# A change to a kernel

A Trainium2 kernel in raw Bass. Each change is traced through the code before it is run; then its result is given, and at the end why.

## The inputs

From the reference program:

~~~python
kernel_name = 'mk_gnn_resnorm_d2_gnn_r8_30dd6c'
~~~

The reference program's inputs, by name, type and shape:

~~~text
x: float32 [6250, 128]
src: int32 [106250]
dst: int32 [106250]
edge_attr_3: float32 [106250, 3]
edge_type_4: int32 [106250]
edge_weight: float32 [106250]
L0_gnn_W_up0: float32 [32, 32]
L0_gnn_W_up1: float32 [32, 32]
L0_gnn_mlp_w0: float32 [8, 64]
L0_gnn_mlp_b0: float32 [64]
L0_gnn_mlp_w1: float32 [64, 64]
L0_gnn_mlp_b1: float32 [64]
L0_gnn_mlp_w2: float32 [64, 128]
L0_gnn_mlp_b2: float32 [128]
L0_gnn_W_out0: float32 [64, 32]
L0_gnn_W_out1: float32 [64, 32]
L1_gnn_W1: float32 [4, 256, 128]
L1_gnn_b1: float32 [4, 128]
L1_gnn_W2: float32 [4, 128, 128]
L1_gnn_b2: float32 [4, 128]
L1_gnn_attn_w: float32 [4, 256]
L1_gnn_attn_b: float32 [4]
L1_gnn_w_ih: float32 [384, 128]
L1_gnn_w_hh: float32 [384, 128]
L1_gnn_b_ih: float32 [384]
L1_gnn_b_hh: float32 [384]
L1_gnn_ln_gamma: float32 [128]
L1_gnn_ln_beta: float32 [128]
~~~

## The kernel

This version passes the check below. Parts that the changes do not touch are left out, as marked.

~~~python
import concourse.bass as bass
from concourse import mybir
from concourse.alu_op_type import AluOpType as ALU
from contextlib import ExitStack
P = 128
N = 6250
E = 106250
H = 128
MUL = 32
NB = 8
T = 4
WIN = 32
TPS = 8
PPS = TPS // 2
SLOTS = 4
STEPS = -(-E // (P * TPS))
TILES = STEPS * TPS
LTILES = TILES + 2 * TPS
NT = -(-N // P)
NP = NT * P
NACC = NP + 16
NACC0 = NP + P
GRP = 7
NG = NT // GRP
PW = H + 1
# ... lines 26 to 28 left out
HALF = P * TPS // 2
# ... lines 30 to 35 left out
def spread(ap, at, n):
    ap = ap.unsqueeze(at)
    shape = list(ap.shape)
    shape[at] = n
    return ap.to_broadcast(shape)
# ... lines 41 to 49 left out
class Mem:
    def __init__(self, nc, ctx):
        self.nc, self.ctx = nc, ctx
    def sb(self, name, shape, dt=f32):
        return self.ctx.enter_context(self.nc.sbuf_tensor(name, shape, dt))
    def ps(self, name, shape, dt=f32):
        return self.ctx.enter_context(self.nc.psum_tensor(name, shape, dt))
# ... lines 57 to 60 left out
def build(nc, a, out):
    top = ExitStack()
    with top:
        m = Mem(nc, top)
        k = dict(
# ... lines 66 to 77 left out
        dram = dict(
            emb=nc.dram_tensor("emb_d", [STEPS + 3, 2 * NB, HALF], f32).ap(),
            node0=nc.dram_tensor("node0_d", [NP, H], f32).ap(),
            p_idx=nc.dram_tensor("p_idx_d", [P, LTILES], u32).ap(),
            q_idx=nc.dram_tensor("q_idx_d", [P, LTILES], u32).ap(),
            key_row=nc.dram_tensor("key_row_d", [STEPS + 2, TPS * P], bf16).ap(),
            x1=nc.dram_tensor("x1_d", [NP, H], f32).ap(),
            x1_t=nc.dram_tensor("x1_t_d", [P, NP], f32).ap(),
            p_tab=nc.dram_tensor("p_tab_d", [NP * T, PW], f32).ap(),
            q_tab=nc.dram_tensor("q_tab_d", [NACC * T, PW], f32).ap(),
        )
        later = update_weights(nc, m)
        with ExitStack() as until_edges1:
# ... lines 91 to 97 stand in the diff
        k["acc_s"] = m.sb("acc_s", [P, NACC])
        edges1(nc, k, dram)
        leftover1(nc, k, dram)
        update(nc, k, dram, later, out)
def layer0_weights(nc, m):
    return dict(
        w0=m.sb("w0", [2 * NB, P]), b0=m.sb("b0", [P, 1]),
        w1=m.sb("w1", [P, P]), b1=m.sb("b1", [P, 1]),
        w2=m.sb("w2", [P, 2 * P]),
        b2=m.sb("b2", [3, 4 * P], bf16), ones=m.sb("ones", [3, P], bf16),
        y=m.sb("y", [P, TILES, 3]),
        dloc=m.sb("dloc0", [P, LTILES]), left=m.sb("left0", [P, LTILES]),
    )
def between_weights(nc, m):
    return dict(
        out_a=m.sb("out_a", [P, MUL]), out_b=m.sb("out_b", [P, MUL]), att=m.sb("att", [P, 2, T]),
        att_b=m.sb("att_b", [P, T]), w_p=m.sb("w_p", [P, T, PW]), w_q=m.sb("w_q", [P, T, PW]),
        bias_q=m.sb("bias_q", [P, T, PW]),
# ... lines 116 to 122 stand in the diff
def load_later(e, a, w, sem):
    pairs = []
    for c in range(3):
        rows = slice(MUL * c, MUL * (c + 1))
        pairs += [(w["out_a"][rows, :], a["W_out1"][MUL:2 * MUL, :]), (w["out_b"][rows, :], a["W_out1"][0:MUL, :])]
    pairs += [(w["out_a"][3 * MUL:P, :], a["W_out0"][0:MUL, :]), (w["out_b"][3 * MUL:P, :], a["W_out0"][MUL:2 * MUL, :])]
    for part, tab in enumerate((w["w_p"], w["w_q"])):
        rows = slice(H * part, H * (part + 1))
# ... lines 131 to 140 stand in the diff
def split3(e, own, src, hi, mid, lo, rest):
    own.then(e.tensor_copy(hi, src))
    own.then(e.tensor_tensor(rest, src, hi, ALU.subtract))
    own.then(e.tensor_copy(mid, rest))
    own.then(e.tensor_tensor(rest, rest, mid, ALU.subtract))
    own.then(e.tensor_copy(lo, rest))
def prepare(nc, a, k, dram, w):
    with ExitStack() as ctx:
        m = Mem(nc, ctx)
        acc = k["acc"]
# ... lines 151 to 157 left out
        spans = [slice(lo * HALF, hi * HALF) for lo, hi in ((0, SPC // 2), (SPC // 2, SPC))]
# ... lines 159 to 163 left out
        p_idx, q_idx = src_i[:].bitcast(u32), dst_i[:].bitcast(u32)
        n_hit, one = m.sb("n_hit", [P, 2]), m.sb("one", [P, 1])
        norm2 = m.sb("norm2", [P, TILES])
        rows, row = STEPS + 2, TPS * P
        dst_r, type_r = (acc[0:rows, n * row:(n + 1) * row] for n in range(2))
        start_r = acc[0:rows, 2 * row:2 * row + PPS]
        key_r = acc[0:rows, 2 * row + PPS:2 * row + PPS + row // 2].bitcast(bf16)
# ... lines 171 to 175 left out
        x_in = m.sb("x_in", [P, 2, GRP, H])
        x_t = m.sb("x_t", [P, GRP * P])
        tab = m.sb("tab", [P, GRP, H])
        ps_t = m.ps("ps_t", [P, 8, P])
        ps_m = m.ps("ps_m", [P, 8, P])
        ps_n = m.ps("ps_n", [1, 2])
# ... lines 182 to 184 left out
        clear_ok, up_clear, w_clear, gate = (m.sem(n) for n in ("clear_ok", "up_clear", "w_clear", "gate"))
# ... lines 186 to 190 left out
        with nc.Block() as block:
            @block.sync
            def _(e):
                for q in range(ECH):
                    e.dma_start(emb[NB * q:NB * q + NB, :],
                                a["length"][q:q + 1, :].to_broadcast([NB, cols])).then_inc(ld_len, 16)
                e.dma_start(dst_i[:], a["dst"]).then_inc(ld_edge, 16)
                e.dma_start(start_i[:], a["start"].to_broadcast([P, LTILES // 2])).then_inc(ld_edge, 16)
# ... lines 199 to 207 left out
                for half in range(2):
# ... lines 209 to 211 left out
                    e.dma_start(w["w2"][lo:hi, P * half:P * (half + 1)], a["mlp_w2"]).then_inc(ld_w, 16)
                    e.dma_start(w["b0"][lo:hi, :], a["mlp_b0"]).then_inc(ld_w, 16)
                    e.dma_start(w["b1"][lo:hi, :], a["mlp_b1"]).then_inc(ld_w, 16)
                e.dma_start(b2f[:], a["mlp_b2"].to_broadcast([3, P])).then_inc(ld_b2, 16)
# ... lines 216 to 224 left out
                for s in range(3):
                    e.dma_start(dram["emb"][STEPS + s], k["zero"][0:2 * NB, :]).then_inc(stored, 16)
                e.wait_ge(row_ok, 1)
                e.dma_start(dram["key_row"], key_r).then_inc(row_st, 16)
                e.wait_ge(idx_ok, 2)
                e.dma_start(dram["p_idx"], p_idx).then_inc(stored, 16)
                e.dma_start(dram["q_idx"], q_idx).then_inc(stored, 16)
                e.wait_ge(split_ok, 1)
                for r, part in enumerate((b2_hi, b2_mid, b2_lo)):
                    for tile in range(4):
                        e.dma_start(w["b2"][r:r + 1, P * tile:P * (tile + 1)], part[r:r + 1, :])\
# ... lines 236 to 240 left out
            def _(e):
# ... lines 242 to 246 left out
                def node_table(g):
# ... lines 248 to 253 left out
                    e.activation(tab[:], ps_m[:, 0:GRP, :], ACT.Copy, scale=float(MUL) ** -0.5)\
                        .then_inc(tab_ok, 1)
                node_table(0)
                with e.Fori(1, EARLY) as g:
                    node_table(g)
                e.wait_ge(g_own, 3)
                for n, span in enumerate(spans):
                    e.wait_ge(clip_ok, n + 1)
                    e.activation(emb[:, span], emb[:, span], ACT.Square, bias=centre[:], scale=float(NB - 1))\
                        .then_inc(s_own, 1)
                    e.wait_ge(s_own, n + 1)
                    e.activation(emb[:, span], emb[:, span], ACT.Exp, scale=-0.5).then_inc(exp_ok, 1)
                e.wait_ge(norm_ok, 1)
                e.activation(norm2[:], norm2[:], ACT.Sqrt).then_inc(root_ok, 1)
                with e.Fori(EARLY, NG) as g:
                    node_table(g)
            @block.gpsimd
            def _(e):
                own = Own(e, g_own)
                e.memset(w_up[:], 0.0).then_inc(up_clear, 1)
                own.then(e.memset(k["ident"][:], 0.0))
                own.then(e.affine_select(out=k["ident"][:], in_=k["ident"][:], compare_op=ALU.not_equal,
                                         fill=1.0, base=0, pattern=[[-1, P]], channel_multiplier=1))
                own.then(e.iota(centre_i[:], pattern=[[0, 1]], base=0, channel_multiplier=1))
                e.iota(k["part"][:], pattern=[[0, 1]], base=0, channel_multiplier=1,
                       allow_small_or_imprecise_dtypes=True)
                e.iota(k["iota"][:], pattern=[[1, T * P]], base=0, channel_multiplier=0,
                       allow_small_or_imprecise_dtypes=True)
# ... lines 282 to 287 stand in the diff
                def load(g, h):
                    e.dma_start(x_in[:, h], x_g[:, bass.ds(g * GRP, GRP), :]).then_inc(ld_x[h], 16)
                def load_again(g, h):
                    e.wait_ge(tr_ok, g - 1)
                    e.sem_inc(gate, 1)
                    load(g, h)
                def store(g):
                    e.wait_ge(tab_ok, g + 1)
                    e.sem_inc(gate, 1)
                    e.dma_start(node0_g[:, bass.ds(g * GRP, GRP), :], tab[:]).then_inc(tab_st, 16)
                for g in range(2):
                    load(g, g)
                with e.Fori(0, (NG - 3) // 2) as i:
# ... lines 301 to 308 left out
            def _(e):
# ... lines 310 to 312 left out
                own.then(e.tensor_scalar(centre[:], centre_i[:], -1.0, None, ALU.mult))
# ... lines 314 to 318 left out
                own.then(e.tensor_tensor(vec2, vec, vec, ALU.mult))
                e.tensor_reduce(norm2[:], vec2, AX.X, ALU.add).then_inc(norm_ok, 1)
# ... lines 321 to 325 left out
                own.then(e.tensor_tensor(dst_r.rearrange(by_pair, q=PPS), dst_r.bitcast(i32).rearrange(by_pair, q=PPS),
                                         spread(start_r.bitcast(i32), 2, 2 * P), ALU.subtract))
                e.scalar_tensor_tensor(key_r, dst_r, float(T), type_r.bitcast(i32), ALU.mult, ALU.add)\
# ... lines 329 to 331 left out
                pairs = "p (g t) -> p g t"
                own.did(e.scalar_tensor_tensor(p_idx, srcf[:], float(T), k["typef"][:], ALU.mult, ALU.add))
# ... lines 334 to 339 left out
                e.sem_inc(idx_ok, 2)
                for n, span in enumerate(spans):
                    e.wait_ge(exp_ok, n + 1)
                    e.scalar_tensor_tensor(emb[:, span], emb[:, span], float(NB) ** 0.5, mask[:, span],
                                           ALU.mult, ALU.mult).then_inc(emb_ok, 1)
# ... lines 345 to 353 left out
                e.sem_inc(hits_ok, 1)
# ... lines 355 to 361 left out
                e.sem_inc(split_ok, 1)
# ... lines 363 to 387 left out
def start_registers(e, tag):
    return [e.alloc_register(f"{tag}_start{p}") for p in range(PPS)]
def run_starts(e, k, j, regs):
    e.load(regs, k["start"][0:1, bass.ds(j * PPS, PPS)])
    return [e.snap(r, min_val=0, max_val=N) for r in regs]
def gather_loop(e, idx, idx_in, table, buf, landed, used, gate):
    slots = len(landed)
    with e.Fori(0, STEPS // slots) as i:
        for h in range(slots):
            e.wait_ge(idx_in[h], i * 16 + 16)
            e.sem_inc(gate, 1)
            e.wait_ge(used, i * slots + (h + 1))
            e.sem_inc(gate, 1)
            for t in range(TPS):
# ... lines 402 to 404 left out
                ).then_inc(landed[h], 16)
# ... lines 406 to 413 left out
        last = e.matmul(ps_w[:, 2 * t:2 * t + 2, :], h2[:, t * P:(t + 1) * P], w["w2"][:], start=False,
                        stop=t % 2 == 1)
# ... lines 416 to 440 left out
def edges0(nc, a, k, dram, w, later):
    with ExitStack() as ctx:
        m = Mem(nc, ctx)
        idx = m.sb("idx0", [P, SLOTS, TPS], u32)
# ... lines 445 to 451 left out
        ps_a = m.ps("ps_a", [P, 2, 4, P])
        idx_in, emb_in, landed = m.sems("idx_in", SLOTS), m.sems("emb_in", 2), m.sems("landed", SLOTS)
        used, gate, h1_mm, h1_ok, h2_mm, h2_ok, w_mm, half_ok, plain_ok, ws_ok, y_ok, own, sum_mm, acc_own = (
            m.sem(n) for n in ("used", "gate0", "h1_mm", "h1_ok", "h2_mm", "h2_ok", "w_mm", "half_ok", "plain_ok",
# ... lines 456 to 458 left out
        with nc.Block() as block:
            @block.sync
            def _(e):
                def load_idx(j, u):
                    e.dma_start(idx[:, u, :], src_v[:, bass.ds(j * TPS, TPS)]).then_inc(idx_in[u], 16)
# ... lines 464 to 472 left out
                with e.Fori(0, STEPS // SLOTS - 1) as i:
                    for u in range(SLOTS):
                        load_emb(i * SLOTS + u, u % 2)
                        e.wait_ge(landed[u], i * (16 * TPS) + 16 * TPS)
# ... lines 477 to 480 left out
                for h in range(2):
                    e.wait_ge(emb_in[h], 16 * (STEPS // 2 + 2 - h))
# ... lines 483 to 486 left out
            def _(e):
                def silu(out, ps, bias, mm, ok, value):
                    e.wait_ge(mm, value)
                    e.activation(out[:], ps[:], ACT.Silu, bias=bias[:]).then_inc(ok, 1)
# ... lines 491 to 507 left out
            def _(e):
# ... lines 509 to 528 left out
                e.sem_inc(acc_own, 2)
                e.sem_inc(plain_ok, 1)
                with e.Fori(0, STEPS // 2) as i:
                    for h in range(2):
                        e.wait_ge(half_ok, i * 2 + (h + 1))
                        e.wait_ge(acc_own, i * 2 + (h + 1))
# ... lines 535 to 541 left out
                        sums(h, 1).then_inc(sum_mm, 1)
            @block.vector
            def _(e):
# ... lines 545 to 549 left out
                def add(j, h):
                    e.load([reg], k["start"][0:1, bass.ds(j * PPS, 1)])
                    at = acc[:, :, bass.ds(e.snap(reg, min_val=0, max_val=N), P)]
                    e.wait_ge(sum_mm, j + 1)
                    e.wait_ge(acc_own, j + 2)
                    e.tensor_tensor(at, at, ps_a[:, h, 0:2, :], ALU.add).then_inc(acc_own, 1)
                def messages(i, u, before):
                    j, h = i * SLOTS + u, u % 2
                    wt, x, mine = tiles_of(ps_w[:, h]), tiles_of(gx[:, u]), msgs[h]
                    s, v, y = x[:, :, 0, :], x[:, :, 1:4, :], w["y"][:, bass.ds(j * TPS, TPS), :]
                    e.wait_ge(landed[u], i * (16 * TPS) + 16 * TPS)
                    e.wait_ge(w_mm, j + 1)
                    mine.ws_product(e, wt, s).then_inc(ws_ok, 1)
                    mine.w0_product(e, wt, s)
                    mine.vy_product(e, v, y).then_inc(own, 1)
                    mine.w2_product(e, wt, v).then_inc(half_ok, 1)
                    e.wait_ge(own, j * 3 + 1)
                    mine.dot_sum(e, 1).then_inc(own, 1)
                    e.wait_ge(half_ok, j + 1)
                    e.sem_inc(used, 1)
# ... lines 570 to 572 left out
                    mine.dot_sum(e, 2).then_inc(own, 1)
                    e.wait_ge(own, j * 3 + 3)
                    mine.w3_product(e, wt).then_inc(plain_ok, 1)
                    one_hot(j + 1, 1 - h)
                e.sem_inc(used, SLOTS)
# ... lines 578 to 584 left out
                e.wait_ge(acc_own, STEPS + 2)
class Turns:
    def __init__(self, turn, gate):
        self.turn, self.gate = turn, gate
    def length(self, plan):
        return sum(x[0] * self.length(x[1]) if isinstance(x[0], int) else 1 for x in plan)
    def emit(self, e, name, plan, done=0, index=()):
        for x in plan:
# ... lines 593 to 598 left out
            else:
                who, work = x
                if who == name:
                    e.wait_ge(self.turn, done + 1)
                    e.sem_inc(self.gate, 1)
                    work(e, index).then_inc(self.turn, 1)
                done = done + 1
def run_if_left(nc, k, m, layer, plan):
    turns = Turns(m.sem("turn"), m.sem("turn_gate"))
    with nc.Block() as block:
        def part(name):
            def run(e):
                flag = e.alloc_register(f"left{layer}_{name}")
                e.load([flag], k["n_left"][0:1, layer:layer + 1])
                with e.If_ne(flag, 0):
                    if name == "sync":
                        e.sem_inc(turns.turn, 1)
# ... lines 616 to 620 left out
def arrived(e, sem, value, turn_nop):
    e.wait_ge(sem, value)
    e.sem_inc(turn_nop, 1)
    return e.nop()
def gather_all(e, idx, table, buf, sem):
    for t in range(TPS):
        e.indirect_dma_start(out=buf[:, t, :], out_offset=None, in_=table,
                             in_offset=bass.IndirectOffsetOnAxis(ap=idx[:, t:t + 1], axis=0)).then_inc(sem, 16)
def leftover0(nc, a, k, dram, w):
    with ExitStack() as ctx:
        m = Mem(nc, ctx)
        idx, emb = m.sb("idx_l", [P, TPS], u32), m.sb("emb_l", [2 * NB, HALF])
# ... lines 633 to 635 left out
        ps_h, ps_w, ps_a = m.ps("ps_hl", [P, HALF]), m.ps("ps_wl", [P, TPS, H]), m.ps("ps_al", [P, 2, P])
# ... lines 637 to 640 left out
        def load(e, index):
            j, = index
            e.dma_start(emb[:], dram["emb"][bass.ds(j, 1)].rearrange("s r n -> (s r) n")).then_inc(in_l, 16)
            e.dma_start(idx[:], src_v[:, bass.ds(j * TPS, TPS)]).then_inc(in_l, 16)
# ... lines 645 to 667 left out
        def add(e, index):
# ... lines 669 to 683 left out
def leftover1(nc, k, dram):
    with ExitStack() as ctx:
        m = Mem(nc, ctx)
        idx, idx_q = m.sb("idx_r", [P, TPS], u32), m.sb("idx_rq", [P, TPS], u32)
        gp, gq = m.sb("gp_r", [P, TPS, PW]), m.sb("gq_r", [P, TPS, PW])
        hid, score = m.sb("hid_r", [P, TPS, H]), m.sb("score_r", [P, TPS])
        sc_t = m.sb("sc_tr", [P, TPS, T])
        hot, hot_n = m.sb("hot_r", [P, TPS, T * P]), m.sb("hot_nr", [P, TPS, P])
        at_key, at_node = m.sb("at_key", [P, TPS]), m.sb("at_node_r", [P, TPS])
        ps_g, ps_s = m.ps("ps_gr", [P, T * P]), m.ps("ps_sr", [T, P])
        in_r, gather_r, nop = m.sem("in_r"), m.sem("gather_r"), m.sem("nop_r")
        def load(e, index):
            j, = index
            cols = bass.ds(j * TPS, TPS)
            e.dma_start(idx[:], dram["p_idx"][:, cols]).then_inc(in_r, 16)
# ... lines 699 to 724 left out
        def add(e, index):
            at = k["acc"][:, bass.ds(index[1] * (T * P), T * P)]
            at_s = k["acc_s"][0:T, bass.ds(index[1] * P, P)]
# ... lines 728 to 738 left out
def between(nc, a, k, dram, later):
    with ExitStack() as ctx:
# ... lines 741 to 752 left out
        w_clear, w_ok, x_ld, x_used, o_mm, sum_ok, var_ok, root_ok, x1_ok, gate = (
# ... lines 754 to 764 left out
        with nc.Block() as block:
            @block.sync
            def _(e):
                pad = (NACC - NP) * T
                e.dma_start(dram["q_tab"][NP * T:NACC * T, :], k["zero"][0:pad, 0:PW]).then_inc(z_st, 16)
                for s in (*p_st, *q_st, x1_st, xt_st):
                    e.sem_inc(s, 16)
                def store_x1(g):
                    e.wait_ge(x1_ok, g + 1)
                    e.dma_start(x1_g[:, bass.ds(g * GRP, GRP), :], x1[:]).then_inc(x1_st, 16)
                def store_x1_t(g):
                    e.wait_ge(t1_ok, g + 1)
                    e.dma_start(dram["x1_t"][:, bass.ds(g * (GRP * P), GRP * P)], x1_t[:]).then_inc(xt_st, 16)
# ... lines 778 to 796 left out
            def _(e):
                e.memset(w_out[:], 0.0).then_inc(w_clear, 1)
                acc = k["acc"][:, 0:2 * NACC0].rearrange("p (b n) -> p b n", b=2)
                e.sem_inc(o_mm, 1)
                e.sem_inc(x_used, 1)
                def load(g):
                    e.wait_ge(x_used, g + 1)
                    e.sem_inc(gate, 1)
                    e.dma_start(x_in[:], x_g[:, bass.ds(g * GRP, GRP), :]).then_inc(x_ld, 16)
                def copy(g):
                    e.wait_ge(o_mm, g + 1)
                    e.tensor_copy(sums[:], acc[:, :, bass.ds(g * (GRP * P), GRP * P)]).then_inc(sums_ok, 1)
# ... lines 809 to 844 left out
            def _(e):
# ... lines 846 to 868 left out
                for s in (p_ok, q_ok):
                    e.sem_inc(s, 1)
# ... lines 871 to 882 left out
            def _(e):
                e.wait_ge(w_clear, 1)
                for c in range(3):
                    rows, vec = slice(MUL * c, MUL * (c + 1)), slice(MUL + c, MUL + c + 3 * (MUL - 1) + 1, 3)
# ... lines 887 to 892 left out
                e.tensor_copy(w_q[:, :, H], att[:, 1, :]).then_inc(w_ok, 1)
# ... lines 894 to 897 left out
                def residual(g):
# ... lines 899 to 901 left out
                    e.scalar_tensor_tensor(x1[:], ps_o[:, 0:GRP, :], 1.0 / ((2 * MUL) ** 0.5 * 16.0), x_in[:],
                                           ALU.mult, ALU.add).then_inc(sum_ok, 1)
                def statistics(g, tiles):
                    if tiles.start == 0:
                        e.wait_ge(sum_ok, g * 4 + 1)
                        e.sem_inc(x_used, 1)
# ... lines 908 to 911 left out
                def variance(g):
                    e.wait_ge(sum_ok, g * 4 + 2)
                    e.sem_inc(gate_v, 1)
# ... lines 915 to 918 left out
                    e.tensor_scalar(rstd[:], mv[:, :, 1], LN_EPS, None, ALU.add).then_inc(var_ok, 1)
# ... lines 920 to 931 left out
                def clear(g):
                    e.wait_ge(sums_ok, g + 1)
                    e.tensor_copy(acc[:, :, bass.ds(g * (GRP * P), GRP * P)], zeros)
                def receiver(g, t):
                    e.wait_ge(q_mm, g * GRP + (t + 1))
                    for n, piece in enumerate(pieces):
                        if t == piece.start:
                            e.wait_ge(q_st[n], g * 16 + 16)
                    e.tensor_tensor(q_buf[:, t, :].rearrange("p (b n) -> p b n", b=2), ps_q[:, :, 0:2 * PW],
                                    bias, ALU.add).then_inc(q_ok, 1)
# ... lines 942 to 944 left out
                with e.Fori(0, NG - 1) as g:
# ... lines 946 to 950 left out
def norm_stats(e, x, stats, mv, rstd, own, at, var_ok, gate):
    for t in range(GRP):
        last = e.bn_stats(stats[:, t, :], x[:, t, :])
    last.then_inc(own, 1)
    e.wait_ge(own, at + 1)
    e.sem_inc(gate, 1)
    for t in range(GRP):
        last = e.bn_aggr(mv[:, t, :], stats[:, t, :])
    last.then_inc(own, 1)
    e.wait_ge(own, at + 2)
    e.tensor_scalar(rstd[:], mv[:, :, 1], LN_EPS, None, ALU.add).then_inc(var_ok, 1)
def norm_apply(e, x, out, mv, rstd, tiles=slice(0, GRP)):
    for t in range(tiles.start, tiles.stop):
        last = e.tensor_scalar(out[:, t, :], x[:, t, :], mv[:, t, 0:1], rstd[:, t:t + 1],
                               ALU.subtract, ALU.mult)
    return last
def edges1(nc, k, dram):
    with ExitStack() as ctx:
        m = Mem(nc, ctx)
        QT = TPS // 2
        idx = m.sb("idx1", [P, SLOTS, TPS], u32)
        gp = m.sb("gp", [P, SLOTS, TPS, PW])
        win = m.sb("win", [P, 2, PPS, PW])
        key_row = m.sb("key_row", [P, 2, TPS * P], bf16)
        hot = m.sb("hot1", [P, 2, TPS, P])
        hot_n = m.sb("hot_n", [P, 2, TPS, WIN])
# ... lines 977 to 1026 stand in the diff
            @block.gpsimd
            def _(e):
# ... lines 1029 to 1046 stand in the diff
                    for t in range(QT * q, QT * (q + 1)):
                        last = e.matmul(ps_e[:, t, 0:PW], hot_x[:, h, t, :], win[:, h, t // 2, :],
                                        start=True, stop=True)
                    last.then_inc(e_mm, 1)
                e.wait_ge(hx_ok, 1)
                e.wait_ge(win_in[0], 16 * PPS)
                for q in range(2):
                    receivers(0, q)
                with e.Fori(0, STEPS // 2) as i:
                    for h in range(2):
                        e.wait_ge(hx_ok, i * 2 + (h + 2))
                        e.wait_ge(win_in[1 - h], i * (16 * PPS) + 16 * PPS * (1 + h))
                        for q in range(2):
                            e.wait_ge(pre_ok, i * 4 + (2 * h + q + 1))
                            receivers(1 - h, q)
                        e.wait_ge(hot_ok, i * 2 + (h + 1))
                        for q in range(2):
                            e.wait_ge(hid_ok, i * 4 + (2 * h + q + 1))
                            for t in range(QT * q, QT * (q + 1)):
# ... lines 1066 to 1074 stand in the diff
                def rows_hot(h, value):
                    e.wait_ge(row_in[h], value)
                    e.tensor_scalar(hot_x[:, h].rearrange("p t n -> p (t n)"), key_row[:, h, :], k["part"][:], None,
                                    ALU.is_equal).then_inc(hx_ok, 1)
                def one_hot(tiles, h):
                    e.tensor_tensor(hot_n[:, h], spread(k["iota"][:, 0:WIN], 1, TPS),
                                    spread(k["dloc"][:, tiles], 2, WIN), ALU.is_equal)
                    e.tensor_tensor(hot_t[:, h], spread(k["iota"][:, 0:T], 1, TPS),
                                    spread(k["typef"][:, tiles], 2, T), ALU.is_equal)
                    e.tensor_tensor(hot[:, h], spread(k["iota"][:, 0:P], 1, TPS),
                                    spread(k["key"][:, tiles], 2, P), ALU.is_equal).then_inc(hot_ok, 1)
                regs = start_registers(e, "sum1")
                def adds(j, h):
                    starts = run_starts(e, k, j, regs)
# ... lines 1089 to 1099 stand in the diff
                    for q in range(2):
                        mine = slice(QT * q, QT * (q + 1))
                        e.wait_ge(e_mm, j * 2 + (q + 1))
                        e.tensor_tensor(hid[:, h, mine, :], ps_e[:, mine, 0:PW], gp[:, u, mine, :],
                                        ALU.add).then_inc(pre_ok, 1)
                    rows_hot(h, i * (16 * SLOTS // 2) + 16 * (u // 2 + 2))
                    e.wait_ge(pre_ok, j * 2 + 2)
                    e.sem_inc(used, 1)
                    if before:
# ... lines 1109 to 1123 stand in the diff
                    for u in range(SLOTS):
                        edge_rows(i, u, True)
                adds(STEPS - 1, 1)
                for s in (acc_own, score_own):
                    e.wait_ge(s, STEPS * PPS + 1)
def update(nc, k, dram, later, out):
    with ExitStack() as ctx:
        m = Mem(nc, ctx)
        half_n = GRP * P // 2
        w2, b2, w_ih, w_hh, b_ih, b_hh, gamma, beta = (later[n] for n in (
            "w2", "b2", "w_ih", "w_hh", "b_ih", "b_hh", "gamma", "beta"))
        b_rz = m.sb("b_rz", [P, 2])
        x1_t, agg_t = m.sb("x1_tu", [P, 2, half_n]), m.sb("agg_t", [P, 2, half_n])
        r, z, cand, diff, both, new_t = (m.sb(n + "_u", [P, 2, half_n]) for n in (
            "r", "z", "cand", "diff", "both", "new_t"))
        x1, x1_beta, new, mid, y = (m.sb(n + "_u", [P, GRP, H]) for n in ("x1", "x1_beta", "new", "mid", "y"))
        stats, mv, rstd = m.sb("stats_u", [P, GRP, 6]), m.sb("mv_u", [P, GRP, 2]), m.sb("rstd_u", [P, GRP])
        ps_a, ps_n = m.ps("ps_au", [P, 2, 512]), m.ps("ps_nu", [P, 8, P])
        ps_r, ps_z, ps_i, ps_h = (m.ps(f"ps_{n}u", [P, 512])[:, 0:half_n] for n in "rzih")
# ... lines 1143 to 1153 left out
        with nc.Block() as block:
            @block.sync
            def _(e):
                e.sem_inc(xt_used, 2)
                e.sem_inc(x_used, 1)
                with e.Fori(0, NG) as g:
                    rows = bass.ds(g * GRP, GRP)
                    e.wait_ge(xt_used, g * 2 + 2)
                    e.dma_start(x1_t[:], dram["x1_t"][:, bass.ds(g * (GRP * P), GRP * P)]
                                .rearrange("p (b n) -> p b n", b=2)).then_inc(xt_ld, 16)
                    e.wait_ge(x_used, g + 1)
                    e.dma_start(x1[:], x1_g[:, rows, :]).then_inc(x_ld, 16)
            @block.gpsimd
            def _(e):
                def both_sum(g, b):
                    e.wait_ge(tanh_ok, g * 2 + (b + 1))
                    e.tensor_tensor(both[:, b, :], x1_t[:, b, :], cand[:, b, :], ALU.add).then_inc(both_ok, 1)
                def beta_sum(g):
                    e.wait_ge(x_ld, g * 16 + 16)
                    e.wait_ge(res_ok, g + 1)
                    e.tensor_tensor(x1_beta[:], x1[:], spread(beta[:], 1, GRP), ALU.add).then_inc(beta_ok, 1)
                    e.wait_ge(beta_ok, g + 1)
                    e.sem_inc(x_used, 1)
# ... lines 1177 to 1179 left out
                def group(g, norm):
# ... lines 1181 to 1186 left out
                    e.sem_inc(xt_used, 1)
# ... lines 1188 to 1191 left out
                def store(g):
                    e.wait_ge(out_ok, g + 2)
                    e.sem_inc(gate_p, 1)
                    e.dma_start(out_g[:, bass.ds(g * GRP, GRP), :], y[:]).then_inc(out_st, 16)
# ... lines 1196 to 1198 left out
                with e.Fori(1, NG) as g:
# ... lines 1200 to 1205 left out
            def _(e):
                def gates(g, b):
                    for out_s, ps, bias, n in ((r, ps_r, b_rz[:, 0:1], 1), (z, ps_z, b_rz[:, 1:2], 2)):
                        e.wait_ge(gate_mm, g * 8 + (b * 4 + n))
                        e.activation(out_s[:, b, :], ps, ACT.Sigmoid, bias=bias).then_inc(rz_ok, 1)
                    e.wait_ge(cand_ok, g * 2 + (b + 2))
                    e.activation(cand[:, b, :], cand[:, b, :], ACT.Tanh, bias=b_ih[:, 2:3]).then_inc(tanh_ok, 1)
                def sums(g, b):
                    e.wait_ge(a_mm, g * 2 + (b + 1))
                    e.activation(agg_t[:, b, :], ps_a[:, b, 0:half_n], ACT.Copy).then_inc(a_ok, 1)
                def nodes(g):
# ... lines 1217 to 1222 left out
                e.preload_act_table(ACT.Sigmoid)
# ... lines 1224 to 1226 left out
                with e.Fori(0, NG - 1) as g:
                    group(g)
                    sums(g + 1, 0)
                    sums(g + 1, 1)
                    nodes(g)
                group(NG - 1)
                nodes(NG - 1)
            @block.tensor
            def _(e):
                acc = k["acc"][:].rearrange("p (n t) -> p t n", t=T)
                def sums(g):
                    for b in range(2):
# ... lines 1239 to 1245 stand in the diff
                    for b in range(2):
                        e.wait_ge(a_ok, g * 2 + (b + 1))
                        for ps, free, value, parts in (
                                (ps_r, rz_ok, g * 4 + (2 * b + 1), ((agg_t, w_ih, 0), (x1_t, w_hh, 0))),
                                (ps_z, rz_ok, g * 4 + (2 * b + 2), ((agg_t, w_ih, 1), (x1_t, w_hh, 1))),
                                (ps_h, mul_ok, g * 2 + (b + 1), ((x1_t, w_hh, 2),)),
                                (ps_i, cand_ok, g * 2 + (b + 1), ((agg_t, w_ih, 2),))):
                            e.wait_ge(free, value)
                            for s, (x, wt, c) in enumerate(parts):
                                last = e.matmul(ps, wt[:, c * H:(c + 1) * H], x[:, b, :], start=s == 0,
# ... lines 1256 to 1265 left out
                e.sem_inc(rz_ok, 2)
                for s in (mul_ok, cand_ok, out_ok, res_ok, new_used):
                    e.sem_inc(s, 1)
# ... lines 1269 to 1272 left out
                with e.Fori(1, NG - 1) as g:
# ... lines 1274 to 1279 left out
            def _(e):
                NORM = 6
                def candidate(g, b):
                    e.wait_ge(rz_ok, g * 4 + (2 * b + 3))
                    e.wait_ge(gate_mm, g * 8 + (4 * b + 3))
                    e.scalar_tensor_tensor(cand[:, b, :], ps_h, b_hh[:, 2:3], r[:, b, :], ALU.add, ALU.mult)\
# ... lines 1286 to 1288 left out
                    e.tensor_tensor(cand[:, b, :], cand[:, b, :], ps_i, ALU.add).then_inc(cand_ok, 1)
                def blend(g, b):
# ... lines 1291 to 1293 left out
                    if b:
                        e.sem_inc(xt_used, 1)
                    e.wait_ge(rz_ok, g * 4 + (2 * b + 4))
                    e.tensor_tensor(diff[:, b, :], diff[:, b, :], z[:, b, :], ALU.mult).then_inc(own_f, 1)
                    e.wait_ge(own_f, g * 4 + (2 * b + 2))
                    e.wait_ge(both_ok, g * 2 + (b + 1))
                    e.tensor_tensor(new_t[:, b, :], both[:, b, :], diff[:, b, :], ALU.add).then_inc(new_t_ok, 1)
# ... lines 1301 to 1303 left out
                def norms(g):
# ... lines 1305 to 1307 left out
                    e.sem_inc(new_used, 1)
                    e.tensor_tensor(mid[:], mid[:], spread(gamma[:], 1, GRP), ALU.mult).then_inc(own_n, 1)
                    e.wait_ge(own_n, g * NORM + 4)
                    e.wait_ge(beta_ok, g + 1)
                    e.tensor_tensor(mid[:], mid[:], x1_beta[:], ALU.add).then_inc(res_ok, 1)
# ... lines 1313 to 1327 left out
                e.tensor_tensor(b_rz[:], b_ih[:, 0:2], b_hh[:, 0:2], ALU.add).then_inc(b_ok, 1)
# ... lines 1329 to 1383 left out
~~~

## The check

Each version is built for the chip and then run in the instruction-level simulator with its race detector on. The run must end, and the outputs must be finite and agree with the reference within bounds. A version can fail by a data race, a semaphore race, a deadlock, NaN or inf, wrong values, a read of memory that it has not written, or a refusal by the build. The simulator fills memory that was never written with NaN and refuses most reads of bytes that still belong to an earlier tile.

## Change 1, to the kernel above

~~~diff
--- before.py
+++ after.py
@@ -91,7 +91,7 @@
             later.update(between_weights(nc, Mem(nc, until_edges1)))
             with ExitStack() as layer0:
                 w = layer0_weights(nc, Mem(nc, layer0))
-                prepare(nc, a, k, dram, w)
+                prepare(nc, a, k, dram, dict(w, b2_1=later["b2"]))
                 edges0(nc, a, k, dram, w, later)
                 leftover0(nc, a, k, dram, w)
             between(nc, a, k, dram, later)
@@ -116,7 +116,7 @@
     )
 def update_weights(nc, m):
     return dict(
-        w2=m.sb("w2_1", [P, T, H]), b2=m.sb("b2_1", [T, H]), w_ih=m.sb("w_ih", [P, 3 * H]),
+        w2=m.sb("w2_1", [P, T, H]), b2=m.sb("b2_1", [P, H]), w_ih=m.sb("w_ih", [P, 3 * H]),
         w_hh=m.sb("w_hh", [P, 3 * H]), b_ih=m.sb("b_ih", [P, 3]), b_hh=m.sb("b_hh", [P, 3]),
         gamma=m.sb("gamma", [P, H]), beta=m.sb("beta", [P, H]),
     )
@@ -131,10 +131,11 @@
         pairs += [(w["att"][:, part, :], a["attn_wT"][rows, :]),
                   (tab[:, :, 0:H], a["W1"][:, rows, :].rearrange("t i o -> i t o"))]
     pairs += [(w["bias_q"][:, :, 0:H], spread(a["b1"], 0, P)), (w["att_b"][:], a["attn_b"].to_broadcast([P, T])),
-              (w["w2"][:], a["W2"].rearrange("t i o -> i t o")), (w["b2"][:], a["b2"]),
+              (w["w2"][:], a["W2"].rearrange("t i o -> i t o")),
               (w["w_ih"][:], a["w_ihT"]), (w["w_hh"][:], a["w_hhT"]), (w["b_ih"][:], a["b_ihT"]),
               (w["b_hh"][:], a["b_hhT"]), (w["gamma"][:], a["gamma"].to_broadcast([P, H])),
               (w["beta"][:], a["beta"].to_broadcast([P, H]))]
+    pairs += [(w["b2"][WIN * p:WIN * p + T, :], a["b2"]) for p in range(PPS)]
     for to, source in pairs:
         e.dma_start(to, source).then_inc(sem, 16)
     return len(pairs)
@@ -282,6 +283,7 @@
                 e.memset(w["w0"][:], 0.0).then_inc(w_clear, 1)
                 e.memset(w["w1"][:], 0.0).then_inc(w_clear, 1)
                 e.memset(w["w2"][:], 0.0).then_inc(w_clear, 1)
+                e.memset(w["b2_1"][:], 0.0)
                 e.memset(k["zero"][:], 0.0).then_inc(clear_ok, 1)
                 x_g = a["x"].rearrange("(t p) f -> p t f", p=P)
                 node0_g = dram["node0"].rearrange("(t p) f -> p t f", p=P)
@@ -977,50 +979,35 @@
         hot_t = m.sb("hot_t", [P, 2, TPS, T])
         hot_x = m.sb("hot_x", [P, 2, TPS, P])
         hid = m.sb("hid", [P, 2, TPS, PW])
-        score, sc = m.sb("score", [P, 2, TPS]), m.sb("sc", [P, TPS, T])
+        score, sc = m.sb("score", [P, 2, TPS]), m.sb("sc", [P, 2, PPS, WIN])
         ps_e = m.ps("ps_e", [P, TPS, 2 * P])
         ps_g = m.ps("ps_g", [P, 2, PPS, P])
-        ps_s = m.ps("ps_s", [T, 2, PPS, P])
+        ps_s = m.ps("ps_s", [P, 2, PPS, WIN])
         idx_in, landed = m.sems("idx_in1", SLOTS), m.sems("landed1", SLOTS)
         win_in, row_in = m.sems("win_in", 2), m.sems("row_in", 2)
-        (used, gate, hot_ok, hx_ok, e_mm, pre_ok, score_ok, hid_ok, sc_ok, sum_mm, acc_own, score_own) = (
+        (used, gate, hot_ok, hx_ok, e_mm, pre_ok, score_ok, hid_ok, sc_ok, sum_mm, acc_own, score_own, zero_ok) = (
             m.sem(n + "_1") for n in ("used", "gate", "hot_ok", "hx_ok", "e_mm", "pre_ok", "score_ok", "hid_ok",
-                                      "sc_ok", "sum_mm", "acc_own", "score_own"))
+                                      "sc_ok", "sum_mm", "acc_own", "score_own", "zero_ok"))
         with nc.Block() as block:
+            def load_windows(e, regs, j, h):
+                for p, start in enumerate(run_starts(e, k, j, regs)):
+                    e.dma_start(win[:, h, p, :], dram["q_tab"][bass.ds(start * T, P), :]).then_inc(win_in[h], 16)
+            def load_row(e, j, h):
+                e.dma_start(key_row[:, h, :], dram["key_row"][bass.ds(j, 1), :].to_broadcast([P, TPS * P]))\
+                    .then_inc(row_in[h], 16)
+            def load_idx(e, j, u):
+                e.dma_start(idx[:, u, :], dram["p_idx"][:, bass.ds(j * TPS, TPS)]).then_inc(idx_in[u], 16)
             @block.sync
             def _(e):
                 regs = start_registers(e, "window")
-                def load_windows(j, h):
-                    for p, start in enumerate(run_starts(e, k, j, regs)):
-                        e.dma_start(win[:, h, p, :], dram["q_tab"][bass.ds(start * T, P), :]).then_inc(win_in[h], 16)
-                def load_row(j, h):
-                    e.dma_start(key_row[:, h, :], dram["key_row"][bass.ds(j, 1), :].to_broadcast([P, TPS * P]))\
-                        .then_inc(row_in[h], 16)
-                def load_idx(j, u):
-                    e.dma_start(idx[:, u, :], dram["p_idx"][:, bass.ds(j * TPS, TPS)]).then_inc(idx_in[u], 16)
                 for u in range(SLOTS):
-                    load_idx(u, u)
+                    load_idx(e, u, u)
                 for h in range(2):
-                    load_row(h, h)
-                    load_windows(h, h)
+                    load_row(e, h, h)
+                    load_windows(e, regs, h, h)
                 for h in range(2):
                     e.wait_ge(hx_ok, h + 1)
-                    load_row(h + 2, h)
-                with e.Fori(0, STEPS // SLOTS - 1) as i:
-                    for u in range(SLOTS):
-                        h = u % 2
-                        e.wait_ge(e_mm, i * (2 * SLOTS) + (2 * u + 2))
-                        load_windows(i * SLOTS + (u + 2), h)
-                        e.wait_ge(hx_ok, i * SLOTS + (u + 3))
-                        load_row(i * SLOTS + (u + 4), h)
-                        e.wait_ge(landed[u], i * (16 * TPS) + 16 * TPS)
-                        load_idx(i * SLOTS + (u + SLOTS), u)
-                for j in range(STEPS - SLOTS, STEPS):
-                    e.wait_ge(e_mm, 2 * j + 2)
-                    load_windows(j + 2, j % 2)
-                    if j + 4 < STEPS + 2:
-                        e.wait_ge(hx_ok, j + 3)
-                        load_row(j + 4, j % 2)
+                    load_row(e, h + 2, h)
                 for h in range(2):
                     e.wait_ge(win_in[h], 16 * PPS * (STEPS // 2 + 1))
                     e.wait_ge(row_in[h], 16 * (STEPS // 2 + 1))
@@ -1029,18 +1016,35 @@
                 gather_loop(e, idx, idx_in, dram["p_tab"], gp, landed, used, gate)
             @block.scalar
             def _(e):
+                regs = start_registers(e, "window_a")
+                def rows(j, h):
+                    for q in range(2):
+                        e.wait_ge(pre_ok, j * 2 + (q + 1))
+                        mine = slice(QT * q, QT * (q + 1))
+                        e.activation(score[:, h, mine], hid[:, h, mine, H], ACT.Sigmoid).then_inc(score_ok, 1)
+                        e.wait_ge(score_ok, j * 2 + (q + 1))
+                        for t in range(QT * q, QT * (q + 1)):
+                            last = e.activation(hid[:, h, t, 0:H], hid[:, h, t, 0:H], ACT.Relu,
+                                                scale=score[:, h, t:t + 1])
+                        last.then_inc(hid_ok, 1)
                 e.preload_act_table(ACT.Sigmoid)
-                with e.Fori(0, STEPS // 2) as i:
-                    for h in range(2):
-                        for q in range(2):
-                            e.wait_ge(pre_ok, i * 4 + (2 * h + q + 1))
-                            mine = slice(QT * q, QT * (q + 1))
-                            e.activation(score[:, h, mine], hid[:, h, mine, H], ACT.Sigmoid).then_inc(score_ok, 1)
-                            e.wait_ge(score_ok, i * 4 + (2 * h + q + 1))
-                            for t in range(QT * q, QT * (q + 1)):
-                                last = e.activation(hid[:, h, t, 0:H], hid[:, h, t, 0:H], ACT.Relu,
-                                                    scale=score[:, h, t:t + 1])
-                            last.then_inc(hid_ok, 1)
+                with e.Fori(0, STEPS // SLOTS - 1) as i:
+                    for u in range(SLOTS):
+                        h = u % 2
+                        rows(i * SLOTS + u, h)
+                        e.wait_ge(e_mm, i * (2 * SLOTS) + (2 * u + 2))
+                        load_windows(e, regs, i * SLOTS + (u + 2), h)
+                        e.wait_ge(hx_ok, i * SLOTS + (u + 3))
+                        load_row(e, i * SLOTS + (u + 4), h)
+                        e.wait_ge(landed[u], i * (16 * TPS) + 16 * TPS)
+                        load_idx(e, i * SLOTS + (u + SLOTS), u)
+                for j in range(STEPS - SLOTS, STEPS):
+                    rows(j, j % 2)
+                    e.wait_ge(e_mm, 2 * j + 2)
+                    load_windows(e, regs, j + 2, j % 2)
+                    if j + 4 < STEPS + 2:
+                        e.wait_ge(hx_ok, j + 3)
+                        load_row(e, j + 4, j % 2)
             @block.tensor
             def _(e):
                 def receivers(h, q):
@@ -1066,9 +1070,9 @@
                                 e.matmul(ps_g[:, h, t // 2, :], hid[:, h, t, 0:H], hot[:, h, t, :],
                                          start=t % 2 == 0, stop=t % 2 == 1)
                         e.wait_ge(sc_ok, i * 2 + (h + 1))
-                        for t in range(TPS):
-                            last = e.matmul(ps_s[:, h, t // 2, 0:WIN], sc[:, t, :], hot_n[:, h, t, :],
-                                            start=t % 2 == 0, stop=t % 2 == 1)
+                        for n in range(2):
+                            last = e.matmul(ps_s[:, h], sc[:, n].rearrange("p g w -> p (g w)"), hot_n[:, h, n::2, :],
+                                            start=n == 0, stop=n == 1)
                         last.then_inc(sum_mm, 1)
             @block.vector
             def _(e):
@@ -1089,11 +1093,12 @@
                     e.wait_ge(sum_mm, j + 1)
                     for p in range(PPS):
                         at = k["acc"][:, bass.ds(starts[p] * T, P)]
-                        at_s = k["acc_s"][0:T, bass.ds(starts[p], WIN)]
+                        mine = slice(WIN * p, WIN * p + T)
+                        at_s = k["acc_s"][mine, bass.ds(starts[p], WIN)]
                         e.wait_ge(acc_own, j * PPS + (p + 1))
                         e.tensor_tensor(at, at, ps_g[:, h, p, :], ALU.add).then_inc(acc_own, 1)
                         e.wait_ge(score_own, j * PPS + (p + 1))
-                        e.tensor_tensor(at_s, at_s, ps_s[:, h, p, 0:WIN], ALU.add).then_inc(score_own, 1)
+                        e.tensor_tensor(at_s, at_s, ps_s[mine, h, p, :], ALU.add).then_inc(score_own, 1)
                 def edge_rows(i, u, before):
                     j, h = i * SLOTS + u, u % 2
                     e.wait_ge(landed[u], i * (16 * TPS) + 16 * TPS)
@@ -1109,15 +1114,20 @@
                         adds(j - 1, 1 - h)
                     e.wait_ge(score_ok, j * 2 + 2)
                     e.wait_ge(hot_ok, j + 1)
-                    e.tensor_tensor(sc[:], hot_t[:, h], spread(score[:, h, :], 2, T), ALU.mult).then_inc(sc_ok, 1)
+                    for n in range(2):
+                        last = e.tensor_tensor(sc[:, n, :, 0:T], hot_t[:, h, n::2, :],
+                                               spread(score[:, h, n::2], 2, T), ALU.mult)
+                    last.then_inc(sc_ok, 1)
                     one_hot(bass.ds(j * TPS + TPS, TPS), 1 - h)
-                e.memset(k["acc_s"][0:T, :], 0.0)
                 e.sem_inc(used, SLOTS)
-                for s in (acc_own, score_own):
-                    e.sem_inc(s, 1)
                 for h in range(2):
                     rows_hot(h, 16)
                 one_hot(slice(0, TPS), 0)
+                e.memset(sc[:], 0.0).then_inc(zero_ok, 1)
+                e.memset(k["acc_s"][:], 0.0).then_inc(zero_ok, 1)
+                e.wait_ge(zero_ok, 2)
+                for s in (acc_own, score_own):
+                    e.sem_inc(s, 1)
                 for u in range(SLOTS):
                     edge_rows(0, u, u > 0)
                 with e.Fori(1, STEPS // SLOTS) as i:
@@ -1239,7 +1249,7 @@
                         nodes = bass.ds(g * (GRP * P) + b * half_n, half_n)
                         for t in range(T):
                             e.matmul(ps_a[:, b, 0:half_n], w2[:, t, :], acc[:, t, nodes], start=t == 0, stop=False)
-                        e.matmul(ps_a[:, b, 0:half_n], b2[:], k["acc_s"][0:T, nodes], start=False, stop=True)\
+                        e.matmul(ps_a[:, b, 0:half_n], b2[:], k["acc_s"][:, nodes], start=False, stop=True)\
                             .then_inc(a_mm, 1)
                 def gates(g):
                     e.wait_ge(xt_ld, g * 16 + 16)
~~~

### Trace

1. Hunks in order.
   - `build`: `prepare` gets `dict(w, b2_1=later["b2"])`.
   - `update_weights`: `b2_1` goes from [T, H] to [P, H].
   - `load_later`: one `b2` load becomes four, at partitions 0, 32, 64 and 96.
   - `prepare`, gpsimd: a memset of `b2_1` is added.
   - `edges1` allocations: `sc` becomes [P, 2, 4, 32], `ps_s` becomes [P, 2, 4, 32], and `zero_ok` is new.
   - sync/scalar: the steady loads of `win`, `key_row` and `idx` move to scalar.
   - tensor: eight score matmuls become two.
   - vector: four partition groups in `acc_s`, strided writes of `sc`, a moved memset of `acc_s` and a new one of `sc`.
   - `update`: the `b2` matmul contracts over 128 partitions.

2. `b2_1` initialisation. Is the memset ordered before the loads? The memset has no increment of its own, but it precedes `e.memset(k["zero"][:], 0.0).then_inc(clear_ok, 1)` on the same queue, and it sits inside `prepare`'s Block. `load_later` takes the later weights. `prepare` did not hold them before, while `edges0(nc, a, k, dram, w, later)` does, and that is a following Block. The key `b2_1` does not replace `w["b2"]`, the bf16 MLP bias. The call site is left out. `return len(pairs)` carries the three extra loads into the count.

3. Bytes of `b2_1`. Rows 32p..32p+3 receive `a["b2"]` for p = 0..3, and the other 112 rows hold zero. The DMAs touch disjoint rows. In `update`, `b2[:]` is [128, 128] and `k["acc_s"][:, nodes]` is [128, 448], so K = 128 and the output takes 1792 B, within one bank. All rows of `acc_s` are cleared by `e.memset(k["acc_s"][:], 0.0)`. The product sums four copies of the type rows. `leftover1` still adds to `acc_s[0:T]`, which is group 0 and is included.

4. Score matmul layout. `sc[:, n]` flattens to 128 stationary columns, column 32g+w. `hot_n[:, h, n::2, :]` is [128, 4, 32], with tiles n, n+2, n+4, n+6. Output row 32g+t, group g', sums sc[n,g,t] times hot_n[2g'+n] over edges. The diagonal g = g' = p holds tiles 2p (n = 0) and 2p+1 (n = 1), the old pair. `ps_s[mine, h, p, :]` with `mine` = 32p..32p+3 reads exactly that, and the off-diagonal blocks go unread. The vector write `sc[:, n, :, 0:T]` uses `hot_t[:, h, n::2, :]` and `score[:, h, n::2]`, both giving four tiles. Shapes are [128, 4, 4] throughout.

5. PSUM banks. `ps_e` takes 8·256·4 = 8192 B (4 banks) and `ps_g` 4096 B (2 banks). `ps_s` was 4096 B, a bank per h; it is now 1024 B, so both halves share one bank. The Trainium skill's PSUM page says that a TensorE write and a VectorE read of one bank and quadrant at once collide, even at disjoint columns. Can the matmuls of step j overlap the reads in `adds(j-1, 1-h)`?
   - j = 1: tensor waits `sc_ok` ≥ 2. Vector in `edge_rows(0, 1, True)` runs `adds(0, 0)` first, then the `sc` products with the second `sc_ok`. VectorE is strict FIFO per the Trainium skill's PSUM page, so the reads are done.
   - j = 50: `sc_ok` ≥ 51 comes after `adds(49, 1)`, and `adds(50, 0)` waits `sum_mm` ≥ 51, which sits on the later matmul.
   - j = 103: the final `adds(STEPS - 1, 1)` waits `sum_mm` 104, and no later score matmul exists.
   
   The alternation is strict, so the shared bank never has two users.

6. Bits in that bank. n = 0 with `start=True` clears the whole bank's bits, the other half's included. The other half's group has already stopped and been read, and n = 1 accumulates only on the current half's 128 columns, whose bits n = 0 set. No second group is open there.

7. `sc` is single-buffered. Could vector overwrite it while matmul j-1 reads? `adds(j-1)` begins with a wait on `sum_mm` ≥ j, ahead of the new products. For j = 0 there is no earlier reader. Columns 4..31 come from `e.memset(sc[:], 0.0)`, and `e.wait_ge(zero_ok, 2)` separates the memsets from the products and the accumulator reads. `sem_inc` on `acc_own` and `score_own` now follows that wait, so its firing at dispatch does no harm.

8. Moved loads, deadlock question. Scalar at j runs `rows(j)`, needing `pre_ok` 2j+2, then `e_mm` 2j+2, already implied by it. It loads windows j+2 and then waits `hx_ok` j+3.
   - j = 0: vector posts `hx_ok` 1 and 2 at start. `edge_rows(0)` needs `row_in[0]` ≥ 32, supplied by sync's `load_row(e, h + 2, h)`, and posts 3.
   - j = 1: the same with `row_in[1]` and `hx_ok` 4.
   - j = 50: `rows_hot` needs row 52, loaded by scalar at j = 48. Before it, vector finishes `edge_rows(49)`, which needs `score_ok` 100 and `sum_mm` 49, both fed by completed scalar rows.
   - Tensor at j needs windows j+1, loaded by scalar at j-1, before scalar needs anything from step j.
   
   `landed[u]` was already passed by vector in the same step. Gather j+4 needs `load_idx` at the end of scalar's step j and `used` from vector; neither waits on gather j+4. No cycle appears.

9. Loop ends. STEPS = ceil(106250/1024) = 104. The scalar loop has 25 trips (j = 0..99), then j = 100..103. Windows reach 105: 53 loads per h, matching `16 * PPS * (STEPS // 2 + 1)`. The rows loaded last are 104 and 105, 53 per h, within the 106 rows of `key_row`. Starts for window 105 occupy 420..423 of 424.

10. Two issuers on one semaphore. Can a wait be met by the wrong DMA? `win_in[0]`: sync adds 64; scalar's first adds follow `e_mm` ≥ 2, whose matmuls waited for 64. `row_in[0]`: 16, then sync's row 2 after `hx_ok` 1, then scalar's row 4 after `hx_ok` 3, behind vector's wait for 32. `row_in[1]` has the same chain with `hx_ok` 2 and 4. `idx_in[u]`: the refill follows `landed[u]` ≥ 128, behind gpsimd's wait for 16. Every later increment is behind the earlier value's consumer.

11. Overwrites by those DMAs. `win` slot h is free once `e_mm` 2j+2 shows both receiver halves done. `key_row` is free at `hx_ok` j+3, and `idx` once all eight gathers land. The removed sync waits all reappear on scalar with equal values. Sync keeps the final waits covering scalar's last loads. ACT is a permitted issuer of plain DMAs.

12. Operands and space. The score adds have one PSUM and one SBUF input, both starting at 32p, so the mixed-quadrant SBUF hazard does not arise. Window columns reach 6250+32 = 6282, below NACC = 6288. Only `sc` grows, from 128 to 1024 B per partition; `acc_s` and `b2_1` already took their bytes on all partitions. The full total rests partly on omitted lines.

13. Weighing. No fault stands. The riskiest new access is the shared `ps_s` bank, closed by `e.wait_ge(sc_ok, ...)` on tensor with `adds(j - 1, 1 - h)` ahead of the `sc_ok` increment. Residual doubt lies in the omitted `load_later` call site and scalar's register use. The forecast is that the version passes.

Verdict before the run: it passes the check (chance of passing: 86 in 100).

### Result

The version passed the check. It also gave the right result on a Trainium2 chip.

## Why change 1 passed

A near version read memory that it had not written, or went out of bounds:

~~~text
RuntimeError: Attempt to read data for sbuf tensor b2_1 (id: 18) accessed memory that's partially uninitialized
~~~

From that version to this one:

~~~diff
--- before.py
+++ after.py
@@ -92,5 +92,5 @@
             with ExitStack() as layer0:
                 w = layer0_weights(nc, Mem(nc, layer0))
-                prepare(nc, a, k, dram, w)
+                prepare(nc, a, k, dram, dict(w, b2_1=later["b2"]))
                 edges0(nc, a, k, dram, w, later)
                 leftover0(nc, a, k, dram, w)
@@ -284,4 +284,5 @@
                 e.memset(w["w1"][:], 0.0).then_inc(w_clear, 1)
                 e.memset(w["w2"][:], 0.0).then_inc(w_clear, 1)
+                e.memset(w["b2_1"][:], 0.0)
                 e.memset(k["zero"][:], 0.0).then_inc(clear_ok, 1)
                 x_g = a["x"].rearrange("(t p) f -> p t f", p=P)
~~~

The change widens `b2_1` from [T, H] to [P, H], and `update` now passes all of it to the matmul beside `k["acc_s"][:, nodes]`, so the contraction runs over 128 partitions. The new loads `w["b2"][WIN * p:WIN * p + T, :]` fill rows 0..3, 32..35, 64..67 and 96..99, which is 16 rows. The other 112 rows have one writer in the printed code, `e.memset(w["b2_1"][:], 0.0)` in `prepare`, which reaches the buffer through `dict(w, b2_1=later["b2"])`.

The near version lacks exactly those two lines. Its run stopped with `sbuf tensor b2_1` and `partially uninitialized`, which fits 16 written rows out of 128. The message names no instruction; the reader is likely the `b2[:]` matmul in `update`, the one printed read of the whole buffer.

The deciding rule is the checker's: every byte that a matmul operand reads must have been written. A zero in the matching `acc_s` row does not excuse the read, because the bias row is still an operand and NaN times zero is not zero.

The memset must also land before the loads, or it would erase the bias. It sits in the Block of `prepare`. `later` otherwise first goes to `edges0`, which follows. The call of `load_later` is left out. The chip run gave the right result.

The trace in hindsight. The forecast was right. Steps 2 and 3 decided it: step 2 found the memset and its place before the loads, and step 3 recounted the bytes as four groups of four rows with "the other 112 rows hold zero". That is the point where the near version failed, although step 13 ranked another access as riskier. Step 2 rested on the left-out call of `load_later`, and step 12 on omitted lines for the space total; the passing run settles both for this version, as well as scalar's register use, which step 13 left open.

To carry over. When a matmul operand is widened to more partitions while its loads still fill only a few rows, list the writer of every remaining row, and check that the clearing write is ordered before the loads it shares the buffer with.
